# Two-layer transformer decoder: latent attention, integer-weight feed-forward, causal attention, low-rank expert mixture

A Trainium2 kernel in Tile, and a series of changes to it. Each change is traced through the code, then its result is given.

The kernel keeps 1024 tokens in `x` as eight tiles of 128 and runs four stages, each closed by a `layernorm` that, except in the last stage, also refreshes the transposed copy `xT`. Both attention stages loop over 16 head pairs and delay each output product by one step through `pending`, so the softmax of one step overlaps the transposes of the one before. In the second layer `seven` forms the q, k and v projections as seven block products that accumulate in the PSUM tags `b0`, `b1` and `b2`, and a list `todo` spreads the projections of pair j + 1 and the output product of pair j - 1 over eight score steps. TensorE multiplies and transposes, ScalarE applies functions and copies, VectorE reduces and empties PSUM, GpSimd forms operand sums, and loads go out from the sync queue. Tile orders all accesses, and a tile whose tag has no free slot waits at its first write for an earlier tile of that tag to be released.

## The inputs

The reference program's inputs, by name, type and shape:

~~~text
L0_attn_hidden_size: float32 [4, 256, 512]
L0_attn_Wq_c: float32 [192, 512]
L0_attn_bq_c: float32 [192]
L0_attn_Wq_up: float32 [6144, 192]
L0_attn_bq_up: float32 [6144]
L0_attn_Wkv_c: float32 [128, 512]
L0_attn_bkv_c: float32 [128]
L0_attn_Wkv_up: float32 [8192, 64]
L0_attn_bkv_up: float32 [8192]
L0_attn_Wo: float32 [512, 128]
L0_attn_bo: float32 [512]
L0_ffn_gate_wq: int32 [1376, 512]
L0_ffn_up_wq: int32 [1376, 512]
L0_ffn_down_wq: int32 [512, 1376]
L0_ffn_gate_scale: float32 [1376]
L0_ffn_up_scale: float32 [1376]
L0_ffn_down_scale: float32 [512]
L1_attn_wq: float32 [512, 6144]
L1_attn_wkv: float32 [512, 8256]
L1_attn_wo: float32 [4096, 512]
L1_ffn_W: float32 [512, 512]
L1_ffn_b: float32 [512]
L1_ffn_Wq: float32 [256, 512]
L1_ffn_Wk: float32 [256, 512]
L1_ffn_A: float32 [8, 16, 512]
L1_ffn_Bm: float32 [8, 512, 16]
~~~

## The kernel

This version passes the check below.

~~~python
import math
from contextlib import ExitStack, contextmanager
import concourse.bass as bass
import concourse.tile as tile
from concourse import mybir
from concourse._compat import with_exitstack
from concourse.masks import make_identity
F32 = mybir.dt.float32
I32 = mybir.dt.int32
AF = mybir.ActivationFunctionType
ALU = mybir.AluOpType
AX = mybir.AxisListType
PSUM = bass.MemoryType.PSUM
P = 128
B, S, D = 4, 256, 512
N = B * S
NT = N // P
DC = D // P
NH = 32
GH = 4
NG = NH // GH
DN, DR, DV = 128, 64, 128
RQ, RKV = 192, 64
RQ2 = RQ // 2
I = 1376
IW = [min(P, I - c) for c in range(0, I, P)]
NI = len(IW)
E, DK, R = 8, 32, 16
EPS = 1e-5
NEG = -1e30
QSCALE = 1.0 / math.sqrt(DN + DR)
@with_exitstack
def tile_decoder2(ctx: ExitStack, tc: tile.TileContext, a: dict, out: bass.AP):
    nc = tc.nc
    const = ctx.enter_context(tc.tile_pool(name="const", bufs=1))
    small = ctx.enter_context(tc.tile_pool(name="small", bufs=4))
    ps = {}
    @contextmanager
    def banks(name, **bufs):
        with tc.tile_pool(name=name, bufs=1, space=PSUM) as pool:
            ps["pool"], ps["bufs"] = pool, bufs
            yield
    def bank(tag, shape=(P, 512)):
        return ps["pool"].tile(list(shape), F32, tag=tag, name=f"ps_{tag}", bufs=ps["bufs"][tag])
    def wload(tag, shape, src):
        t = wts.tile(shape, F32, tag=tag, name=f"w_{tag}")
        nc.sync.dma_start(out=t, in_=src)
        return t
    def mm(o, pairs):
        for i, (l, r) in enumerate(pairs):
            nc.tensor.matmul(o, l, r, start=(i == 0), stop=(i == len(pairs) - 1))
    ident = const.tile([P, P], F32, name="ident")
    make_identity(nc, ident)
    mask = const.tile([P, 2, P], F32, name="mask")
    nc.gpsimd.memset(mask, 0.0)
    nc.gpsimd.affine_select(
        out=mask, in_=mask, pattern=[[0, 2], [-1, P]], compare_op=ALU.is_ge,
        fill=NEG, base=0, channel_multiplier=1,
    )
    x = const.tile([P, NT, D], F32, name="x")
    xT = const.tile([P, DC, N], F32, name="xT")
    fb = const.tile([P, D], F32, name="fb")
    gsc = const.tile([P, NI], F32, name="gsc")
    usc = const.tile([P, NI], F32, name="usc")
    def layernorm(t, transposed=True):
        xt = x[:, t, :]
        st = small.tile([P, 6], F32, name="st")
        nc.vector.bn_stats(st, xt)
        mv = small.tile([P, 2], F32, name="mv")
        nc.vector.bn_aggr(mv, st)
        ve = small.tile([P, 1], F32, name="ve")
        nc.vector.tensor_scalar(ve, mv[:, 1:2], EPS, None, ALU.add)
        sd = small.tile([P, 1], F32, name="sd")
        nc.scalar.activation(sd, ve, AF.Sqrt)
        rs = small.tile([P, 1], F32, name="rs")
        nc.vector.reciprocal(rs, sd)
        nc.vector.tensor_scalar(xt, xt, mv[:, 0:1], rs, ALU.subtract, ALU.mult)
        if transposed:
            tp = bank("t", (P, DC, P))
            for d in range(DC):
                nc.tensor.transpose(tp[:, d, :], x[:, t, d * P:(d + 1) * P], ident)
            nc.vector.tensor_copy(xT[:, :, t * P:(t + 1) * P], tp)
    NP = NH // 2
    FP = 4
    LW = DR + RKV + 1
    ps0 = ExitStack()
    ps0.enter_context(banks("ps0", p=2, s=2, t=2, o=2))
    with tc.tile_pool(name="l0", bufs=1) as l0, tc.tile_pool(name="l0b", bufs=2) as l0b:
        wkn = l0.tile([P, NH, RKV + 1], F32, name="wkn")
        nc.sync.dma_start(out=wkn, in_=a["wkn"])
        wm = l0.tile([RQ2 + 1, 2, NH, LW], F32, name="wm")
        def load_qn(g):
            t = l0b.tile([P, GH, RQ + 1], F32, tag="wqn", name="wqn", bufs=3)
            nc.sync.dma_start(out=t, in_=a["wqn"][:, g * GH:(g + 1) * GH, :])
            return t
        wqc = l0.tile([P, DC, RQ], F32, name="wqc")
        wkvc = l0.tile([P, DC, DR + RKV], F32, name="wkvc")
        cb = l0.tile([P, 3], F32, name="cb")
        wvl = l0.tile([P, NP, DV], F32, name="wvl")
        bv = l0.tile([P, NH], F32, name="bv")
        wo0 = l0.tile([P, D], F32, name="wo0")
        for g in range(NG):
            wqn = load_qn(g)
            if g == 1:
                nc.sync.dma_start(out=wqc, in_=a["wqc"])
                nc.sync.dma_start(out=wkvc, in_=a["wkvc"])
                nc.sync.dma_start(out=cb[:RQ2, 0:2], in_=a["bqc"])
                nc.sync.dma_start(out=cb[:, 2:3], in_=a["bkvc"])
            if g >= 4:
                nc.sync.dma_start(out=xT[:, g - 4, :], in_=a["xT"][:, g - 4, :])
            heads = slice(g * GH, (g + 1) * GH)
            for m in range(2):
                rows_m = RQ2 + m
                pj = bank("p", (P, GH, RKV + 1))
                for hh in range(GH):
                    mm(pj[:rows_m, hh, :], [
                        (wqn[:, hh, m * RQ2:m * RQ2 + rows_m], wkn[:, g * GH + hh, :])
                    ])
                if m == 0:
                    nc.scalar.copy(wm[:rows_m, m, heads, DR:], pj[:rows_m])
                else:
                    nc.vector.tensor_copy(wm[:rows_m, m, heads, DR:], pj[:rows_m])
        nc.sync.dma_start(out=wm[:RQ2, 0, :, :DR], in_=a["wqr0"])
        nc.sync.dma_start(out=wm[:, 1, :, :DR], in_=a["wqr1"])
        nc.sync.dma_start(out=bv, in_=a["bv"])
        nc.sync.dma_start(out=wvl, in_=a["wvl"])
        nc.sync.dma_start(out=x, in_=a["x"])
        bo = l0.tile([P, D], F32, name="bo")
        nc.sync.dma_start(out=bo, in_=a["rows"][:, 0, :])
        nc.sync.dma_start(out=fb, in_=a["rows"][:, 2, :])
        nc.sync.dma_start(out=wo0, in_=a["wo0"])
        nc.sync.dma_start(out=gsc, in_=a["gsc"])
        nc.sync.dma_start(out=usc, in_=a["usc"])
        qcT = l0.tile([RQ2 + 1, 2, N], F32, name="qcT")
        kT = l0.tile([P, N], F32, name="kT")
        cN = l0.tile([P, NT, RKV], F32, name="cN")
        nc.vector.memset(qcT[RQ2:RQ2 + 1, 1, :], 1.0)
        for hf in range(2):
            cols = bass.ts(hf, 512)
            for m in range(2):
                pj = bank("p")
                mm(pj[:RQ2], [(wqc[:, c, m * RQ2:(m + 1) * RQ2], xT[:, c, cols]) for c in range(DC)])
                nc.vector.tensor_scalar(qcT[:RQ2, m, cols], pj[:RQ2], cb[:RQ2, m:m + 1], None, ALU.add)
            pj = bank("p")
            mm(pj, [(wkvc[:, c, :], xT[:, c, cols]) for c in range(DC)])
            nc.vector.tensor_scalar(kT[:, cols], pj, cb[:, 2:3], None, ALU.add)
        qh = {}
        def q_unit(h, hf):
            if h not in qh:
                qh[h] = l0b.tile([P, N], F32, tag=f"qh{h % 2}", name=f"qh{h}")
            cols = bass.ts(hf, 512)
            pj = bank("p")
            mm(pj, [
                (wm[:RQ2, 0, h, :P], qcT[:RQ2, 0, cols]),
                (wm[:, 1, h, :P], qcT[:, 1, cols]),
            ])
            nc.scalar.activation(qh[h][:, cols], pj, AF.Copy, scale=QSCALE)
        for u in [(h, hf) for h in range(2) for hf in range(2)]:
            q_unit(*u)
        beta = l0.tile([P, NT, NH], F32, name="beta")
        for t in range(NT):
            toks = bass.ts(t, P)
            pj = bank("p", (P, NH))
            mm(pj, [
                (qcT[:RQ2, 0, toks], wm[:RQ2, 0, :, P]),
                (qcT[:, 1, toks], wm[:, 1, :, P]),
            ])
            nc.scalar.activation(beta[:, t, :], pj, AF.Copy, scale=QSCALE)
        for t in range(NT):
            tp = bank("t", (P, P))
            nc.tensor.transpose(tp, kT[:, bass.ts(t, P)], ident)
            nc.vector.tensor_copy(cN[:, t, :], tp[:, DR:])
        for t in range(NT):
            nc.gpsimd.tensor_tensor(x[:, t, :], x[:, t, :], bo, ALU.add)
        bvs = l0.tile([P, 1], F32, name="bvs")
        nc.vector.tensor_reduce(bvs, bv, AX.X, ALU.add)
        oacc = l0.tile([P, N], F32, name="oacc")
        def scores0(j, b):
            keys = bass.ts(b, S)
            scs = []
            for h in (2 * j, 2 * j + 1):
                sc = bank("s", (P, 2, S))
                for qt in range(2):
                    mm(sc[:, qt, :], [(qh[h][:, bass.ts(2 * b + qt, P)], kT[:, keys])])
                scs.append(sc)
            nmx = small.tile([P, 2, 2], F32, name="nmx")
            for i, sc in enumerate(scs):
                nc.vector.tensor_reduce(nmx[:, i, :], sc, AX.X, ALU.max, negate=True)
            be = beta[:, 2 * b:2 * b + 2, 2 * j:2 * j + 2].rearrange("p t h -> p h t")
            nmb = small.tile([P, 2, 2], F32, name="nmb")
            nc.vector.tensor_tensor(nmb, nmx, be, ALU.subtract)
            bias = small.tile([P, 2, 2], F32, name="ebias")
            nc.vector.tensor_tensor(bias, nmb, be, ALU.add)
            pr = l0b.tile([P, 2, 2, S], F32, tag="pr", name="pr")
            sm = small.tile([P, 2, 2], F32, name="sm")
            for i, sc in enumerate(scs):
                for qt in range(2):
                    nc.scalar.activation(
                        pr[:, i, qt, :], sc[:, qt, :], AF.Exp, bias=bias[:, i, qt:qt + 1],
                        accum_out=sm[:, i, qt:qt + 1],
                    )
            return pr, sm
        def softmax0(pr, sm):
            rc = small.tile([P, 2, 2], F32, name="rc")
            for i in range(2):
                nc.vector.reciprocal(rc[:, i, :], sm[:, i, :])
                for qt in range(2):
                    nc.vector.tensor_scalar(
                        pr[:, i, qt, :], pr[:, i, qt, :], rc[:, i, qt:qt + 1], None, ALU.mult
                    )
            return pr
        def transposes0(pr):
            pTs = []
            for i in range(2):
                tp = bank("t", (P, 2, S))
                for kt in range(2):
                    for qt in range(2):
                        nc.tensor.transpose(
                            tp[:, kt, qt * P:(qt + 1) * P], pr[:, i, qt, kt * P:(kt + 1) * P], ident
                        )
                pT = l0b.tile([P, 2, S], F32, tag=f"pT{i}", name=f"pT{i}")
                nc.vector.tensor_copy(pT, tp)
                pTs.append(pT)
            return pTs
        pc = {}
        def output0(j, b, pTs):
            if j not in pc:
                pc[j] = l0b.tile([P, N], F32, tag="pc", name=f"pc{j}", bufs=2 * FP)
            po = bank("o", (P, S))
            for kt in range(2):
                for i in range(2):
                    nc.tensor.matmul(
                        po[i * RKV:(i + 1) * RKV, :], cN[:, 2 * b + kt, :], pTs[i][:, kt, :],
                        start=(kt == 0), stop=(kt == 1),
                    )
            nc.scalar.copy(pc[j][:, bass.ts(b, S)], po)
        def value_unit(j0, hf):
            cols = bass.ts(hf, 512)
            pj = bank("p")
            mm(pj, [(wvl[:, j, :], pc[j][:, cols]) for j in range(j0, j0 + FP)])
            if j0 == 0:
                nc.vector.tensor_scalar(oacc[:, cols], pj, bvs, None, ALU.add)
            else:
                nc.vector.tensor_tensor(oacc[:, cols], pj, oacc[:, cols], ALU.add)
        pending, flush = None, []
        for j in range(NP):
            todo = [(h, hf) for h in (2 * j + 2, 2 * j + 3) for hf in range(2)] if j + 1 < NP else []
            for b in range(B):
                pr, sm = scores0(j, b)
                if pending:
                    pTs = transposes0(pending[2])
                if todo:
                    q_unit(*todo.pop(0))
                if flush and b >= 2:
                    value_unit(*flush.pop(0))
                if pending:
                    output0(pending[0], pending[1], pTs)
                pending = (j, b, softmax0(pr, sm))
            if j % FP == FP - 1:
                flush += [(j + 1 - FP, hf) for hf in range(2)]
        output0(pending[0], pending[1], transposes0(pending[2]))
        for u in flush:
            value_unit(*u)
        for t in range(NT):
            pj = bank("p")
            mm(pj, [(oacc[:, t * P:(t + 1) * P], wo0)])
            nc.vector.tensor_tensor(x[:, t, :], pj, x[:, t, :], ALU.add)
            layernorm(t)
    wts = ctx.enter_context(tc.tile_pool(name="wts", bufs=2))
    def load_pair(tag, name, j):
        g, c0 = j // 2, (j % 2) * 2 * DN
        return wload(tag, [P, DC, 2 * DN], a[name][g, :, :, c0:c0 + 2 * DN])
    def load_v(g):
        t = wts.tile([P, DC, GH * DV], F32, tag="wc", name="w_wc", bufs=1)
        nc.sync.dma_start(out=t, in_=a["wv1"][g])
        return t
    with tc.tile_pool(name="f0", bufs=1) as f0, tc.tile_pool(name="f0b", bufs=2) as f0b:
        dsc = f0.tile([P, D], F32, name="dsc")
        nc.sync.dma_start(out=dsc, in_=a["rows"][:, 1, :])
        wd = f0.tile([P, NI, D], F32, name="wd")
        hT = [f0.tile([P, N], F32, tag=f"hT{c}", name=f"hT{c}") for c in range(NI)]
        def load_int(dst, src, w, name, shape):
            wi = f0b.tile(shape, I32, tag="wi" + name, name="wi" + name)
            nc.sync.dma_start(out=wi[:w], in_=src)
            nc.gpsimd.tensor_copy(dst, wi[:w])
        def load_gu(c):
            w, got = IW[c], []
            for name in ("wg", "wu"):
                wf = f0b.tile([P, DC, w], F32, tag=name, name=name)
                src = a[name][:, c * DC * P:c * DC * P + DC * w].rearrange("p (d i) -> p d i", d=DC)
                load_int(wf, src, P, name, [P, DC, w])
                got.append(wf)
            return got
        ahead = load_gu(0)
        for c, w in enumerate(IW):
            wg, wu = ahead
            if c + 1 < NI:
                ahead = load_gu(c + 1)
            load_int(wd[:w, c, :], a["wd"][c * P:c * P + w, :], w, "wd", [P, D])
            for hf in range(2):
                cols = bass.ts(hf, 512)
                pg = bank("p")
                mm(pg[:w], [(wg[:, d, :], xT[:, d, cols]) for d in range(DC)])
                pu = bank("s")
                mm(pu[:w], [(wu[:, d, :], xT[:, d, cols]) for d in range(DC)])
                sg = f0b.tile([P, 512], F32, name="sg")
                nc.scalar.activation(sg[:w], pg[:w], AF.Silu, scale=gsc[:w, c:c + 1])
                nc.vector.scalar_tensor_tensor(
                    hT[c][:w, cols], pu[:w], usc[:w, c:c + 1], sg[:w], ALU.mult, ALU.mult
                )
        wq, wk, wv, wo = {0: load_pair("wa", "wq1", 0)}, {0: load_pair("wb", "wk1", 0)}, {0: load_v(0)}, {}
        for t in range(NT):
            po = bank("o")
            mm(po, [(hT[c][:w, t * P:(t + 1) * P], wd[:w, c, :]) for c, w in enumerate(IW)])
            y = f0b.tile([P, D], F32, name="y")
            nc.vector.tensor_tensor(y, po, dsc, ALU.mult)
            nc.gpsimd.tensor_tensor(x[:, t, :], x[:, t, :], y, ALU.add)
            layernorm(t)
    ps0.close()
    HN = N // 2
    with banks("ps1", b0=1, b1=1, b2=1, q=1, s=2, t=1, o=1), \
            tc.tile_pool(name="l1", bufs=2) as l1, tc.tile_pool(name="l1x", bufs=1) as l1x:
        qn, kn, v, att = {}, {}, {}, {}
        def xblock(k, m):
            return xT[:, 2 * k:2 * k + 2, m * HN:(m + 1) * HN]
        def xcomb(name, l, r):
            t = l1x.tile([P, 2, HN], F32, name=name)
            nc.vector.tensor_tensor(t, l, r, ALU.subtract)
            return t
        t3 = xcomb("t3", xblock(1, 1), xblock(0, 1))
        t1 = xblock(0, 1)
        nc.vector.tensor_tensor(t1, t1, xblock(0, 0), ALU.subtract)
        t2 = xcomb("t2", xblock(1, 1), t1)
        t4 = xcomb("t4", xblock(1, 0), t2)
        right = (xblock(0, 0), t2, xblock(1, 0), t3, t1, t4, xblock(1, 1))
        def left(w, n, tag, bufs):
            l11, l12 = w[:, 0:2, 0:n], w[:, 2:4, 0:n]
            l21, l22 = w[:, 0:2, n:2 * n], w[:, 2:4, n:2 * n]
            c = l1.tile([P, 4, 2, n], F32, tag=tag, name=f"c_{tag}", bufs=bufs)
            s1, s2, s3, s4 = (c[:, i] for i in range(4))
            nc.gpsimd.tensor_tensor(s1, l21, l22, ALU.add)
            nc.gpsimd.tensor_tensor(s2, s1, l11, ALU.subtract)
            nc.gpsimd.tensor_tensor(s3, l11, l21, ALU.subtract)
            nc.gpsimd.tensor_tensor(s4, l12, s2, ALU.subtract)
            return (l11, s2, l12, s3, s1, l22, s4)
        def seven(multiply, shape, dst, scale=1.0):
            st = {}
            def tmp(name):
                t = l1.tile([P, *shape], F32, tag=name, name=name)
                st[name] = t
                return t
            def product(i, tag, first):
                if first:
                    st[tag] = bank(tag, (P, *shape))
                multiply(i, st[tag], first)
                return st[tag]
            def plus(out, acc, other):
                nc.vector.scalar_tensor_tensor(out, acc, scale, st[other], ALU.mult, ALU.add)
            return [
                lambda: nc.scalar.activation(tmp("p1"), product(0, "b0", True), AF.Copy, scale=scale),
                lambda: plus(tmp("u2"), product(1, "b1", True), "p1"),
                lambda: nc.scalar.activation(dst(0, 0), product(2, "b0", False), AF.Copy, scale=scale),
                lambda: plus(tmp("u3"), product(3, "b1", False), "p1"),
                lambda: plus(dst(1, 1), product(4, "b2", True), "u3"),
                lambda: plus(dst(1, 0), product(5, "b1", False), "p1"),
                lambda: plus(dst(0, 1), product(6, "b2", False), "u2"),
            ]
        def qk_units(j):
            if j >= NP:
                return []
            units = []
            for w, tag, store, scale in ((wq, "cq", qn, QSCALE), (wk, "ck", kn, 1.0)):
                lhs = left(w[j], DN, tag, 1)
                for n in range(2):
                    store[2 * j + n] = l1.tile([P, N], F32, tag=f"{tag}o{n}", name=f"{tag}{2 * j + n}")
                def multiply(i, acc, first, lhs=lhs):
                    for k in range(2):
                        nc.tensor.matmul(
                            acc, lhs[i][:, k, :], right[i][:, k, :],
                            start=first and k == 0, stop=k == 1, skip_group_check=True,
                        )
                def dst(n, m, store=store):
                    return store[2 * j + n][:, m * HN:(m + 1) * HN]
                units += seven(multiply, (HN,), dst, scale)
            return units
        def v_units(g):
            if g >= NG:
                return []
            n = 2 * DV
            lhs = left(wv[g], n, "cv", 1)
            v[g] = l1.tile([P, NT, GH * DV], F32, tag="v", name=f"v{g}")
            units = []
            for t0 in (0, 2):
                def multiply(i, acc, first, t0=t0):
                    for tt in range(2):
                        for k in range(2):
                            nc.tensor.matmul(
                                acc[:, tt, :], right[i][:, k, (t0 + tt) * P:(t0 + tt + 1) * P],
                                lhs[i][:, k, :], start=first and tt == 0 and k == 0,
                                stop=k == 1, skip_group_check=True,
                            )
                def dst(nn, m, t0=t0):
                    return v[g][:, 4 * m + t0:4 * m + t0 + 2, nn * n:(nn + 1) * n]
                units += seven(multiply, (2, n), dst)
            return units
        def o_unit(j, t):
            pj = bank("q")
            mm(pj, [(att[j][:, i, t * P:(t + 1) * P], wo[j][:, i, :]) for i in range(2)])
            nc.vector.tensor_tensor(x[:, t, :], pj, x[:, t, :], ALU.add)
        def scores1(h, b):
            sc = bank("s", (P, 3, P))
            q0, q1 = bass.ts(2 * b, P), bass.ts(2 * b + 1, P)
            mm(sc[:, 0, :], [(qn[h][:, q0], kn[h][:, q0])])
            mm(sc[:, 1:3, :], [(qn[h][:, q1], kn[h][:, b * S:(b + 1) * S])])
            diag = sc[:, 0:3:2, :]
            nc.vector.tensor_tensor(diag, diag, mask, ALU.add)
            nmx = small.tile([P, 2], F32, name="nmx")
            parts = (slice(0, 1), slice(1, 3))
            for qt, pt in enumerate(parts):
                nc.vector.tensor_reduce(nmx[:, qt:qt + 1], sc[:, pt, :], AX.XY, ALU.max, negate=True)
            pr = l1.tile([P, 3, P], F32, tag="pr", name="pr", bufs=3)
            sm = small.tile([P, 2], F32, name="sm")
            for qt, pt in enumerate(parts):
                nc.scalar.activation(
                    pr[:, pt, :], sc[:, pt, :], AF.Exp, bias=nmx[:, qt:qt + 1],
                    accum_out=sm[:, qt:qt + 1],
                )
            return pr, sm
        def softmax1(pr, sm):
            rc = small.tile([P, 2], F32, name="rc")
            nc.vector.reciprocal(rc, sm)
            for qt, pt in enumerate((slice(0, 1), slice(1, 3))):
                nc.vector.tensor_scalar(pr[:, pt, :], pr[:, pt, :], rc[:, qt:qt + 1], None, ALU.mult)
            return pr
        def transposes1(pr):
            tp = bank("t", (P, 3, P))
            for i in range(3):
                nc.tensor.transpose(tp[:, i, :], pr[:, i, :], ident)
            pT = l1.tile([P, 3, P], F32, tag="pT", name="pT")
            nc.vector.tensor_copy(pT, tp)
            return pT
        def output1(h, b, pT):
            j, (g, hh) = h // 2, divmod(h, GH)
            if j not in att:
                att[j] = l1.tile([P, 2, N], F32, tag="att", name=f"att{j}")
            hv = slice(hh * DV, (hh + 1) * DV)
            po = bank("o", (P, S))
            nc.tensor.matmul(po, v[g][:, 2 * b, hv], pT[:, 0:2, :], start=True, stop=False)
            nc.tensor.matmul(po[:, P:], v[g][:, 2 * b + 1, hv], pT[:, 2, :], start=False, stop=True)
            nc.scalar.copy(att[j][:, h % 2, b * S:(b + 1) * S], po)
        def merged(*lists):
            keyed = [((i + 0.5) / len(us), n, u) for n, us in enumerate(lists) for i, u in enumerate(us)]
            return [u for _, _, u in sorted(keyed, key=lambda e: e[:2])]
        for u in qk_units(0) + v_units(0):
            u()
        pending, v_todo = None, []
        for j in range(NP):
            if j + 1 < NP:
                wq[j + 1], wk[j + 1] = load_pair("wa", "wq1", j + 1), load_pair("wb", "wk1", j + 1)
            wo[j] = wload("wd", [P, 2, D], a["wo1"][j // 2, :, 2 * (j % 2):2 * (j % 2) + 2, :])
            if j % 2 == 0:
                if j // 2 + 1 < NG:
                    wv[j // 2 + 1] = load_v(j // 2 + 1)
                v_todo = v_units(j // 2 + 1)
            nv = len(v_todo) if j % 2 else len(v_todo) // 2
            o_todo = [lambda t=t: o_unit(j - 1, t) for t in range(NT)] if j else []
            todo = merged(qk_units(j + 1) + v_todo[:nv], o_todo)
            v_todo = v_todo[nv:]
            for i in range(2 * B):
                h, b = 2 * j + i // B, i % B
                now = todo[len(todo) * i // (2 * B):len(todo) * (i + 1) // (2 * B)]
                pr, sm = scores1(h, b)
                for u in now[:len(now) // 2]:
                    u()
                if pending:
                    pT = transposes1(pending[2])
                for u in now[len(now) // 2:]:
                    u()
                if pending:
                    output1(pending[0], pending[1], pT)
                pending = (h, b, softmax1(pr, sm))
        output1(pending[0], pending[1], transposes1(pending[2]))
        wf = wts.tile([P, DC, D], F32, tag="wc", name="wf", bufs=1)
        nc.sync.dma_start(out=wf, in_=a["wf"])
        wqk = wts.tile([P, DC, 2 * E * DK], F32, tag="we", name="wqk", bufs=1)
        nc.sync.dma_start(out=wqk, in_=a["wqk"])
        wA = wload("wa", [P, DC, E * R], a["wA"])
        wB = wload("wd", [P, D], a["wB"])
        for t in range(NT):
            o_unit(NP - 1, t)
            layernorm(t)
    with banks("ps2", p=2, s=2, t=2, o=2), tc.tile_pool(name="f1", bufs=2) as f1:
        iscale = 1.0 / math.sqrt(DK)
        for t in range(NT):
            cols = bass.ts(t, P)
            xts = [xT[:, d, cols] for d in range(DC)]
            pqk = bank("p", (P, 2, E * DK))
            mm(pqk, [(xts[d], wqk[:, d, :]) for d in range(DC)])
            qs = f1.tile([P, E * DK], F32, name="qs")
            nc.scalar.copy(qs, pqk[:, 0, :])
            qk = f1.tile([P, E, DK], F32, name="qk")
            nc.vector.tensor_tensor(qk.rearrange("p e d -> p (e d)"), pqk[:, 1, :], qs, ALU.mult)
            se = small.tile([P, E], F32, name="se")
            nc.vector.tensor_reduce(se, qk, AX.X, ALU.add)
            nmx = small.tile([P, 1], F32, name="nmx1")
            nc.vector.tensor_reduce(nmx, se, AX.X, ALU.max, negate=True)
            nms = small.tile([P, 1], F32, name="nms")
            nc.vector.tensor_scalar(nms, nmx, iscale, None, ALU.mult)
            we = small.tile([P, E], F32, name="we")
            sm = small.tile([P, 1], F32, name="sm1")
            nc.scalar.activation(we, se, AF.Exp, bias=nms, scale=iscale, accum_out=sm)
            rc = small.tile([P, 1], F32, name="rc1")
            nc.vector.reciprocal(rc, sm)
            wn = small.tile([P, E], F32, name="wn")
            nc.vector.tensor_scalar(wn, we, rc, None, ALU.mult)
            ph = bank("s", (P, E, R))
            mm(ph, [(xts[d], wA[:, d, :]) for d in range(DC)])
            hw = f1.tile([P, E, R], F32, name="hw")
            nc.vector.tensor_tensor(hw, ph, wn.unsqueeze(2).to_broadcast([P, E, R]), ALU.mult)
            tp = bank("t", (P, P))
            nc.tensor.transpose(tp, hw.rearrange("p e r -> p (e r)"), ident)
            hwT = f1.tile([P, P], F32, name="hwT")
            nc.vector.tensor_copy(hwT, tp)
            po = bank("o")
            mm(po, [(xts[d], wf[:, d, :]) for d in range(DC)] + [(hwT, wB)])
            nc.gpsimd.tensor_tensor(x[:, t, :], x[:, t, :], fb, ALU.add)
            nc.vector.tensor_tensor(x[:, t, :], po, x[:, t, :], ALU.add)
            layernorm(t, transposed=False)
            nc.sync.dma_start(out=out[t * P:(t + 1) * P, :], in_=x[:, t, :])
def _layouts(i):
    import numpy as np
    def chunks(w):
        return w.reshape(-1, P, w.shape[1]).transpose(1, 0, 2)
    def groups(w):
        return w.reshape(DC, P, NG, GH * DN).transpose(2, 1, 0, 3)
    def int_chunks(w):
        wt = chunks(w.T)
        return np.concatenate([wt[:, :, c * P:c * P + n].reshape(P, -1) for c, n in enumerate(IW)], axis=1)
    def columns(s):
        full = np.zeros((NI * P,), s.dtype)
        full[:I] = s
        return full.reshape(NI, P).T
    i = {k: np.asarray(v) for k, v in i.items()}
    x = i["L0_attn_hidden_size"].reshape(N, D)
    kvc = i["L0_attn_Wkv_c"]
    bkvc = i["L0_attn_bkv_c"]
    q = np.concatenate([i["L0_attn_Wq_up"], i["L0_attn_bq_up"][:, None]], axis=1)
    q = q.reshape(NH, DN + DR, RQ + 1)
    qr = q[:, DN:].transpose(2, 0, 1)
    kv = np.concatenate([i["L0_attn_Wkv_up"], i["L0_attn_bkv_up"][:, None]], axis=1)
    kv = kv.reshape(NH, DN + DV, RKV + 1)
    wkv = i["L1_attn_wkv"]
    o = {
        "x": x.reshape(NT, P, D).transpose(1, 0, 2),
        "xT": chunks(x.T),
        "wqc": chunks(i["L0_attn_Wq_c"].T),
        "bqc": i["L0_attn_bq_c"].reshape(2, RQ2).T,
        "wkvc": chunks(np.concatenate([kvc[RKV:], kvc[:RKV]], axis=0).T),
        "bkvc": np.concatenate([bkvc[RKV:], bkvc[:RKV]])[:, None],
        "wqn": q[:, :DN].transpose(1, 0, 2),
        "wqr0": qr[:RQ2],
        "wqr1": qr[RQ2:],
        "wkn": kv[:, :DN].transpose(1, 0, 2),
        "wvl": kv[:, DN:, :RKV].reshape(NH // 2, 2, DV, RKV).transpose(1, 3, 0, 2).reshape(P, NH // 2, DV),
        "bv": kv[:, DN:, RKV].T,
        "wo0": i["L0_attn_Wo"].T,
        "rows": np.broadcast_to(
            np.stack([i["L0_attn_bo"], i["L0_ffn_down_scale"], i["L1_ffn_b"]]), (P, 3, D)
        ),
        "wg": int_chunks(i["L0_ffn_gate_wq"]),
        "wu": int_chunks(i["L0_ffn_up_wq"]),
        "wd": i["L0_ffn_down_wq"].T,
        "gsc": columns(i["L0_ffn_gate_scale"]),
        "usc": columns(i["L0_ffn_up_scale"]),
        "wq1": groups(i["L1_attn_wq"].reshape(D, NH, DN + DR)[:, :, :DN]),
        "wk1": groups(wkv[:, :NH * DN]),
        "wv1": groups(wkv[:, NH * DN:NH * (DN + DV)]),
        "wo1": i["L1_attn_wo"].reshape(NG, GH, DV, D).transpose(0, 2, 1, 3),
        "wf": chunks(i["L1_ffn_W"].T),
        "wqk": chunks(np.concatenate([i["L1_ffn_Wq"], i["L1_ffn_Wk"]], axis=0).T),
        "wA": chunks(i["L1_ffn_A"].reshape(E * R, D).T),
        "wB": i["L1_ffn_Bm"].transpose(0, 2, 1).reshape(E * R, D),
    }
    return {k: np.ascontiguousarray(v) for k, v in o.items()}
def kernel(**inputs):
    import concourse.bacc as bacc
    from concourse.bass_utils import run_bass_kernel_spmd
    nc = bacc.Bacc("TRN2", target_bir_lowering=False, num_devices=1)
    arrays, args = {}, {}
    for name, v in _layouts(inputs).items():
        arrays[f"in_{name}"] = v
        args[name] = nc.dram_tensor(
            f"in_{name}", v.shape, mybir.dt.from_np(v.dtype), kind="ExternalInput"
        ).ap()
    out = nc.dram_tensor("out_0", (N, D), F32, kind="ExternalOutput").ap()
    with tile.TileContext(nc) as tc:
        tile_decoder2(tc, args, out)
    r = run_bass_kernel_spmd(nc, [arrays], core_ids=[0])
    return r.results[0]["out_0"].reshape(B, S, D)
~~~

## The check

Each version is built for the chip and then run in the instruction-level simulator with its race detector on. The run must end, and the outputs must be finite and agree with the reference within bounds. A version can fail by a data race (a PSUM bank conflict among them), a semaphore race, a deadlock, NaN or inf, wrong values, a read of memory that it has not written, or a refusal by the build. The simulator fills memory that was never written with NaN and refuses most reads of bytes that still belong to an earlier tile. Tile gives a tile its slot at its first write; tiles of one tag take their slots in the order in which the code first writes them, while other ready work may be reordered; a deadlock over slots is found when the kernel is built.

## Change 1, to the kernel above

~~~diff
--- before.py
+++ after.py
@@ -127,7 +127,6 @@
         nc.sync.dma_start(out=x, in_=a["x"])
         bo = l0.tile([P, D], F32, name="bo")
         nc.sync.dma_start(out=bo, in_=a["rows"][:, 0, :])
-        nc.sync.dma_start(out=fb, in_=a["rows"][:, 2, :])
         nc.sync.dma_start(out=wo0, in_=a["wo0"])
         nc.sync.dma_start(out=gsc, in_=a["gsc"])
         nc.sync.dma_start(out=usc, in_=a["usc"])
@@ -403,8 +402,62 @@
                     return v[g][:, 4 * m + t0:4 * m + t0 + 2, nn * n:(nn + 1) * n]
                 units += seven(multiply, (2, n), dst)
             return units
+        def o_units(j):
+            if j < 0:
+                return None, []
+            n, lhs, rhs, units = D // 2, [], [], []
+            def combine():
+                l11, l12, l21, l22 = (
+                    att[j][:, k, m * HN:(m + 1) * HN] for m in range(2) for k in range(2)
+                )
+                r11, r12, r21, r22 = (wo[j][:, k, m * n:(m + 1) * n] for k in range(2) for m in range(2))
+                sc = l1.tile([P, 4, HN], F32, tag="co", name="co", bufs=1)
+                s1, s2, s3, s4 = (sc[:, i] for i in range(4))
+                nc.gpsimd.tensor_tensor(s1, l21, l22, ALU.add)
+                nc.gpsimd.tensor_tensor(s2, s1, l11, ALU.subtract)
+                nc.gpsimd.tensor_tensor(s3, l11, l21, ALU.subtract)
+                nc.gpsimd.tensor_tensor(s4, l12, s2, ALU.subtract)
+                tc4 = l1.tile([P, 4, n], F32, tag="ct", name="ct", bufs=1)
+                u1, u2, u3, u4 = (tc4[:, i] for i in range(4))
+                nc.gpsimd.tensor_tensor(u1, r12, r11, ALU.subtract)
+                nc.gpsimd.tensor_tensor(u2, r22, u1, ALU.subtract)
+                nc.gpsimd.tensor_tensor(u3, r22, r12, ALU.subtract)
+                nc.gpsimd.tensor_tensor(u4, r21, u2, ALU.subtract)
+                lhs.extend((l11, s2, l12, s3, s1, l22, s4))
+                rhs.extend((r11, u2, r21, u3, u1, u4, r22))
+            for t0 in (0, 2):
+                st = {}
+                xb = [[x[:, 4 * m + t0:4 * m + t0 + 2, k * n:(k + 1) * n] for k in range(2)] for m in range(2)]
+                def product(i, tag, first, t0=t0, st=st):
+                    if first:
+                        st[tag] = bank(tag, (P, 2, n))
+                    for tt in range(2):
+                        nc.tensor.matmul(
+                            st[tag][:, tt, :], lhs[i][:, (t0 + tt) * P:(t0 + tt + 1) * P], rhs[i],
+                            start=first and tt == 0, stop=True, skip_group_check=True,
+                        )
+                    return st[tag]
+                def plus(m, k, *args, xb=xb, product=product):
+                    acc = product(*args)
+                    nc.vector.tensor_tensor(xb[m][k], acc, xb[m][k], ALU.add)
+                def first(xb=xb, product=product):
+                    p1 = l1.tile([P, 2, n], F32, tag="p1", name="p1", bufs=1)
+                    nc.scalar.copy(p1, product(0, "b0", True))
+                    for m, k in ((0, 1), (1, 1), (1, 0)):
+                        nc.gpsimd.tensor_tensor(xb[m][k], xb[m][k], p1, ALU.add)
+                steps = [
+                    first,
+                    lambda plus=plus: plus(0, 1, 1, "b1", True),
+                    lambda plus=plus: plus(0, 0, 2, "b0", False),
+                    lambda plus=plus: plus(1, 1, 3, "b1", False),
+                    lambda plus=plus: plus(1, 1, 4, "b2", True),
+                    lambda plus=plus: plus(1, 0, 5, "b1", False),
+                    lambda plus=plus: plus(0, 1, 6, "b2", False),
+                ]
+                units += steps
+            return combine, [lambda u=units[i:i + 2]: [f() for f in u] for i in range(0, len(units), 2)]
         def o_unit(j, t):
-            pj = bank("q")
+            pj = bank(f"b{t % 3}")
             mm(pj, [(att[j][:, i, t * P:(t + 1) * P], wo[j][:, i, :]) for i in range(2)])
             nc.vector.tensor_tensor(x[:, t, :], pj, x[:, t, :], ALU.add)
         def scores1(h, b):
@@ -463,8 +516,9 @@
                     wv[j // 2 + 1] = load_v(j // 2 + 1)
                 v_todo = v_units(j // 2 + 1)
             nv = len(v_todo) if j % 2 else len(v_todo) // 2
-            o_todo = [lambda t=t: o_unit(j - 1, t) for t in range(NT)] if j else []
-            todo = merged(qk_units(j + 1) + v_todo[:nv], o_todo)
+            q_todo = qk_units(j + 1)
+            combine, o_todo = o_units(j - 1)
+            todo = q_todo[:7] + o_todo + q_todo[7:] + v_todo[:nv]
             v_todo = v_todo[nv:]
             for i in range(2 * B):
                 h, b = 2 * j + i // B, i % B
~~~

The load of `fb` is removed, and the per-token `o_unit` calls in the pair loop are replaced by a seven-product scheme, `o_units`, with its operand sums in `combine`. Two things are to be checked: whether `fb` is written before the `ps2` loop adds it to `x`, and whether `lhs` and `rhs` are filled before `product` indexes them.

`fb = const.tile([P, D], F32, name="fb")` stays, and the `ps2` loop still adds `fb` to `x`. The deleted `nc.sync.dma_start(out=fb, in_=a["rows"][:, 2, :])` was its load, so that read has no writer. This is a fault, but it lies in the last loop of the code.

`lhs` and `rhs` start empty and are filled inside `combine`. The pair loop binds `combine` but never calls it, so `lhs[i]` in `product` would index an empty list.

One line comes before both. `qk_units(0)` has run `tmp("p1")`, which asks pool `l1` for tag `p1` with the pool's `bufs=2`. At j = 1 `todo` has 28 entries, and entry 7, reached at i = 2, begins with `first`. Its opening line is `p1 = l1.tile([P, 2, n], F32, tag="p1", name="p1", bufs=1)`. Tiles of one tag in a pool share one set of slots, so a count of 1 contradicts the 2, and the build stops there before `product(0, "b0", True)` is evaluated.

Verdict: the build refuses it.

Result: the version was refused by the build.

~~~text
AssertionError: In a pool, same tags must have the same bufs, align_bytes and offset, but bufs 1 != 2 or align_bytes 32 != 32 or offset None != None for p1
  line 651, in kernel: tile_decoder2(tc, args, out)
  line 528, in tile_decoder2: u()
  line 458, in <lambda>: return combine, [lambda u=units[i:i + 2]: [f() for f in u] for i in range(0, len(units), 2)]
  line 444, in first: p1 = l1.tile([P, 2, n], F32, tag="p1", name="p1", bufs=1)
~~~

## Change 2, to the kernel above

~~~diff
--- before.py
+++ after.py
@@ -482,10 +482,10 @@
         output1(pending[0], pending[1], transposes1(pending[2]))
         wf = wts.tile([P, DC, D], F32, tag="wc", name="wf", bufs=1)
         nc.sync.dma_start(out=wf, in_=a["wf"])
-        wqk = wts.tile([P, DC, 2 * E * DK], F32, tag="we", name="wqk", bufs=1)
-        nc.sync.dma_start(out=wqk, in_=a["wqk"])
+        wqk = [wload("wb", [P, 2, 2 * E * DK], a["wqk"][:, 2 * k:2 * k + 2, :]) for k in range(2)]
         wA = wload("wa", [P, DC, E * R], a["wA"])
         wB = wload("wd", [P, D], a["wB"])
+        fb = wload("wd", [P, D], a["rows"][:, 2, :])
         for t in range(NT):
             o_unit(NP - 1, t)
             layernorm(t)
@@ -495,7 +495,7 @@
             cols = bass.ts(t, P)
             xts = [xT[:, d, cols] for d in range(DC)]
             pqk = bank("p", (P, 2, E * DK))
-            mm(pqk, [(xts[d], wqk[:, d, :]) for d in range(DC)])
+            mm(pqk, [(xts[d], wqk[d // 2][:, d % 2, :]) for d in range(DC)])
             qs = f1.tile([P, E * DK], F32, name="qs")
             nc.scalar.copy(qs, pqk[:, 0, :])
             qk = f1.tile([P, E, DK], F32, name="qk")
~~~

The single `wqk` tile becomes two half tiles under tag `wb`, and `fb` is loaded again late under tag `wd`. Two things are to be checked: whether `wqk[d // 2][:, d % 2, :]` names the weights that `wqk[:, d, :]` named, and whether the `wd` slot that `fb` needs is freed by `o_unit(NP - 1, t)` calls that do not wait on `fb`.

`a["wqk"]` has `DC` = 4 chunks of 512 columns, and half `k` loads chunks 2k and 2k + 1. For d = 0, 1, 2, 3 the index `wqk[d // 2][:, d % 2, :]` names half 0 chunk 0, half 0 chunk 1, half 1 chunk 0 and half 1 chunk 1, which are chunks 0 to 3 in order. A half is 2 × 512 × 4 = 4096 B per partition, the size of a `wk1` tile. The two `wb` slots last held `wk[14]` and `wk[15]`, whose readers ran at j = 13 and j = 14.

The two `wd` slots last held `wo[14]` and `wo[15]`. `o_unit(14, t)` ran at j = 15, so `wB` takes the first slot. `fb` takes the second once the eight `o_unit(NP - 1, t)` calls have read `wo[15]`. Those calls use `att[15]`, `x` and bank `q`, and the `layernorm(t)` between them uses `x` and bank `t`; the DMAs coded behind the load are the output stores. The wait ends, and the name `fb` in `ps2` is this loaded tile.

Verdict: it passes the check.

Result: the version passed the check.

## Change 3, on top of change 2

~~~diff
--- before.py
+++ after.py
@@ -59,7 +59,6 @@
     )
     x = const.tile([P, NT, D], F32, name="x")
     xT = const.tile([P, DC, N], F32, name="xT")
-    fb = const.tile([P, D], F32, name="fb")
     gsc = const.tile([P, NI], F32, name="gsc")
     usc = const.tile([P, NI], F32, name="usc")
     def layernorm(t, transposed=True):
@@ -127,7 +126,6 @@
         nc.sync.dma_start(out=x, in_=a["x"])
         bo = l0.tile([P, D], F32, name="bo")
         nc.sync.dma_start(out=bo, in_=a["rows"][:, 0, :])
-        nc.sync.dma_start(out=fb, in_=a["rows"][:, 2, :])
         nc.sync.dma_start(out=wo0, in_=a["wo0"])
         nc.sync.dma_start(out=gsc, in_=a["gsc"])
         nc.sync.dma_start(out=usc, in_=a["usc"])
@@ -318,7 +316,7 @@
             layernorm(t)
     ps0.close()
     HN = N // 2
-    with banks("ps1", b0=1, b1=1, b2=1, q=1, s=2, t=1, o=1), \
+    with banks("ps1", b0=1, b1=1, b2=1, s=2, t=2, o=1), \
             tc.tile_pool(name="l1", bufs=2) as l1, tc.tile_pool(name="l1x", bufs=1) as l1x:
         qn, kn, v, att = {}, {}, {}, {}
         def xblock(k, m):
@@ -346,7 +344,7 @@
         def seven(multiply, shape, dst, scale=1.0):
             st = {}
             def tmp(name):
-                t = l1.tile([P, *shape], F32, tag=name, name=name)
+                t = l1.tile([P, *shape], F32, tag=name, name=name, bufs=1)
                 st[name] = t
                 return t
             def product(i, tag, first):
@@ -403,8 +401,60 @@
                     return v[g][:, 4 * m + t0:4 * m + t0 + 2, nn * n:(nn + 1) * n]
                 units += seven(multiply, (2, n), dst)
             return units
+        def o_units(j):
+            if j < 0:
+                return []
+            n = D // 2
+            l11, l12, l21, l22 = (att[j][:, k, m * HN:(m + 1) * HN] for m in range(2) for k in range(2))
+            r11, r12, r21, r22 = (wo[j][:, k, m * n:(m + 1) * n] for k in range(2) for m in range(2))
+            sc = l1.tile([P, 4, HN], F32, tag="co", name="co", bufs=1)
+            s1, s2, s3, s4 = (sc[:, i] for i in range(4))
+            nc.gpsimd.tensor_tensor(s1, l21, l22, ALU.add)
+            nc.gpsimd.tensor_tensor(s2, s1, l11, ALU.subtract)
+            nc.gpsimd.tensor_tensor(s3, l11, l21, ALU.subtract)
+            nc.gpsimd.tensor_tensor(s4, l12, s2, ALU.subtract)
+            tc4 = l1.tile([P, 4, n], F32, tag="ct", name="ct", bufs=1)
+            u1, u2, u3, u4 = (tc4[:, i] for i in range(4))
+            nc.gpsimd.tensor_tensor(u1, r12, r11, ALU.subtract)
+            nc.gpsimd.tensor_tensor(u2, r22, u1, ALU.subtract)
+            nc.gpsimd.tensor_tensor(u3, r22, r12, ALU.subtract)
+            nc.gpsimd.tensor_tensor(u4, r21, u2, ALU.subtract)
+            lhs = (l11, s2, l12, s3, s1, l22, s4)
+            rhs = (r11, u2, r21, u3, u1, u4, r22)
+            units = []
+            for t0 in (0, 2):
+                st = {}
+                xb = [[x[:, 4 * m + t0:4 * m + t0 + 2, k * n:(k + 1) * n] for k in range(2)] for m in range(2)]
+                def product(i, tag, first, t0=t0, st=st):
+                    if first:
+                        st[tag] = bank(tag, (P, 2, n))
+                    for tt in range(2):
+                        nc.tensor.matmul(
+                            st[tag][:, tt, :], lhs[i][:, (t0 + tt) * P:(t0 + tt + 1) * P], rhs[i],
+                            start=first and tt == 0, stop=True, skip_group_check=True,
+                        )
+                    return st[tag]
+                def plus(m, k, *args, xb=xb, product=product):
+                    acc = product(*args)
+                    nc.vector.tensor_tensor(xb[m][k], acc, xb[m][k], ALU.add)
+                def first(xb=xb, product=product):
+                    p1 = l1.tile([P, 2, n], F32, tag="p1", name="p1", bufs=1)
+                    nc.scalar.copy(p1, product(0, "b0", True))
+                    for m, k in ((0, 1), (1, 1), (1, 0)):
+                        nc.gpsimd.tensor_tensor(xb[m][k], xb[m][k], p1, ALU.add)
+                steps = [
+                    first,
+                    lambda plus=plus: plus(0, 1, 1, "b1", True),
+                    lambda plus=plus: plus(0, 0, 2, "b0", False),
+                    lambda plus=plus: plus(1, 1, 3, "b1", False),
+                    lambda plus=plus: plus(1, 1, 4, "b2", True),
+                    lambda plus=plus: plus(1, 0, 5, "b1", False),
+                    lambda plus=plus: plus(0, 1, 6, "b2", False),
+                ]
+                units += steps
+            return [lambda u=units[i:i + 2]: [f() for f in u] for i in range(0, len(units), 2)]
         def o_unit(j, t):
-            pj = bank("q")
+            pj = bank(f"b{t % 3}")
             mm(pj, [(att[j][:, i, t * P:(t + 1) * P], wo[j][:, i, :]) for i in range(2)])
             nc.vector.tensor_tensor(x[:, t, :], pj, x[:, t, :], ALU.add)
         def scores1(h, b):
@@ -448,9 +498,6 @@
             nc.tensor.matmul(po, v[g][:, 2 * b, hv], pT[:, 0:2, :], start=True, stop=False)
             nc.tensor.matmul(po[:, P:], v[g][:, 2 * b + 1, hv], pT[:, 2, :], start=False, stop=True)
             nc.scalar.copy(att[j][:, h % 2, b * S:(b + 1) * S], po)
-        def merged(*lists):
-            keyed = [((i + 0.5) / len(us), n, u) for n, us in enumerate(lists) for i, u in enumerate(us)]
-            return [u for _, _, u in sorted(keyed, key=lambda e: e[:2])]
         for u in qk_units(0) + v_units(0):
             u()
         pending, v_todo = None, []
@@ -463,8 +510,8 @@
                     wv[j // 2 + 1] = load_v(j // 2 + 1)
                 v_todo = v_units(j // 2 + 1)
             nv = len(v_todo) if j % 2 else len(v_todo) // 2
-            o_todo = [lambda t=t: o_unit(j - 1, t) for t in range(NT)] if j else []
-            todo = merged(qk_units(j + 1) + v_todo[:nv], o_todo)
+            q_todo = qk_units(j + 1)
+            todo = q_todo[:7] + o_units(j - 1) + q_todo[7:] + v_todo[:nv]
             v_todo = v_todo[nv:]
             for i in range(2 * B):
                 h, b = 2 * j + i // B, i % B
~~~

The early `fb` goes, tag `q` gives its bank to `t`, `seven` temporaries get one slot, and a seven-product `o_units` replaces the loop's `o_unit` calls. Two things are to be checked: whether `p1`, shared by `seven` and `o_units`, is read for the last time before its next first write, and whether `att[j - 1]` is fully written when `o_units(j - 1)` emits its sums.

`tmp("p1")` and `first` both ask pool `l1` for `p1` with `bufs=1`, 2048 B per partition each. In a `seven`, step 0 writes it and steps 1, 3 and 5 read it; in `first`, three GpSimd adds read it. `todo` holds a whole `seven` in `q_todo[:7]`, then all of `o_units`, then whole `seven`s again, so each last read is coded before the next first write.

`att[0]` is filled by `output1`, one step behind `scores1`. After j = 0 `pending` holds h = 1, b = 3, and `output1` for it runs at j = 1, i = 0, writing `att[0][:, 1, 768:1024]`. `o_units(0)` emits its sums in `todo = q_todo[:7] + o_units(j - 1) + q_todo[7:] + v_todo[:nv]`, ahead of `for i in range(2 * B):`. Its first sum, `nc.gpsimd.tensor_tensor(s1, l21, l22, ALU.add)`, reads `l22`, which is `att[0][:, 1, 512:1024]`. Tile orders it behind writes coded earlier, so columns 768 to 1023 are read while their bytes still belong to an earlier tile. A chip would add that stale data.

Verdict: it reads memory that it has not written, or goes out of bounds.

Result: the version read memory that it had not written, or went out of bounds.

~~~text
RuntimeError: Attempt to read data for sbuf tensor att0_4737 (id: 822) accessed memory that's potentially conflicting with
  - pc13_3092 (line 226, id: 506)
~~~

## Change 4, to the kernel above

~~~diff
--- before.py
+++ after.py
@@ -403,8 +403,62 @@
                     return v[g][:, 4 * m + t0:4 * m + t0 + 2, nn * n:(nn + 1) * n]
                 units += seven(multiply, (2, n), dst)
             return units
+        def o_units(j):
+            if j < 0:
+                return None, []
+            n, lhs, rhs, units = D // 2, [], [], []
+            def combine():
+                l11, l12, l21, l22 = (
+                    att[j][:, k, m * HN:(m + 1) * HN] for m in range(2) for k in range(2)
+                )
+                r11, r12, r21, r22 = (wo[j][:, k, m * n:(m + 1) * n] for k in range(2) for m in range(2))
+                sc = l1.tile([P, 4, HN], F32, tag="co", name="co", bufs=1)
+                s1, s2, s3, s4 = (sc[:, i] for i in range(4))
+                nc.gpsimd.tensor_tensor(s1, l21, l22, ALU.add)
+                nc.gpsimd.tensor_tensor(s2, s1, l11, ALU.subtract)
+                nc.gpsimd.tensor_tensor(s3, l11, l21, ALU.subtract)
+                nc.gpsimd.tensor_tensor(s4, l12, s2, ALU.subtract)
+                tc4 = l1.tile([P, 4, n], F32, tag="ct", name="ct", bufs=1)
+                u1, u2, u3, u4 = (tc4[:, i] for i in range(4))
+                nc.gpsimd.tensor_tensor(u1, r12, r11, ALU.subtract)
+                nc.gpsimd.tensor_tensor(u2, r22, u1, ALU.subtract)
+                nc.gpsimd.tensor_tensor(u3, r22, r12, ALU.subtract)
+                nc.gpsimd.tensor_tensor(u4, r21, u2, ALU.subtract)
+                lhs.extend((l11, s2, l12, s3, s1, l22, s4))
+                rhs.extend((r11, u2, r21, u3, u1, u4, r22))
+            for t0 in (0, 2):
+                st = {}
+                xb = [[x[:, 4 * m + t0:4 * m + t0 + 2, k * n:(k + 1) * n] for k in range(2)] for m in range(2)]
+                def product(i, tag, first, t0=t0, st=st):
+                    if first:
+                        st[tag] = bank(tag, (P, 2, n))
+                    for tt in range(2):
+                        nc.tensor.matmul(
+                            st[tag][:, tt, :], lhs[i][:, (t0 + tt) * P:(t0 + tt + 1) * P], rhs[i],
+                            start=first and tt == 0, stop=True, skip_group_check=True,
+                        )
+                    return st[tag]
+                def plus(m, k, *args, xb=xb, product=product):
+                    acc = product(*args)
+                    nc.vector.tensor_tensor(xb[m][k], acc, xb[m][k], ALU.add)
+                def first(xb=xb, product=product):
+                    p1 = l1.tile([P, 2, n], F32, tag="p1", name="p1", bufs=1)
+                    nc.scalar.copy(p1, product(0, "b0", True))
+                    for m, k in ((0, 1), (1, 1), (1, 0)):
+                        nc.gpsimd.tensor_tensor(xb[m][k], xb[m][k], p1, ALU.add)
+                steps = [
+                    first,
+                    lambda plus=plus: plus(0, 1, 1, "b1", True),
+                    lambda plus=plus: plus(0, 0, 2, "b0", False),
+                    lambda plus=plus: plus(1, 1, 3, "b1", False),
+                    lambda plus=plus: plus(1, 1, 4, "b2", True),
+                    lambda plus=plus: plus(1, 0, 5, "b1", False),
+                    lambda plus=plus: plus(0, 1, 6, "b2", False),
+                ]
+                units += steps
+            return combine, [lambda u=units[i:i + 2]: [f() for f in u] for i in range(0, len(units), 2)]
         def o_unit(j, t):
-            pj = bank("q")
+            pj = bank(f"b{t % 3}")
             mm(pj, [(att[j][:, i, t * P:(t + 1) * P], wo[j][:, i, :]) for i in range(2)])
             nc.vector.tensor_tensor(x[:, t, :], pj, x[:, t, :], ALU.add)
         def scores1(h, b):
~~~

A function `o_units` is defined, and `o_unit` takes its accumulator from `b0`, `b1` and `b2` in turn instead of `q`. Two things are to be checked: whether `o_unit` tiles that `merged` places between the steps of a `seven` can get their single-slot banks without a circular wait, and whether defining `o_units` leaves the emitted instructions otherwise unchanged.

A `seven` uses `b0` for products 0 and 2, `b1` for 1, 3 and 5, and `b2` for 4 and 6. With 21 steps and 8 calls, `merged` puts t = 0, on `b0`, between products 0 and 1, and t = 1, on `b1`, between products 3 and 4. Each waits for the `seven` tile ahead of it in its tag. Releasing `b0` takes product 2 and its copy; releasing `b1` takes product 5 and its add with `p1`. These steps use banks already held and nothing of `o_unit`, so they can go ahead. A `seven` in turn waits for no `o_unit` tiles but those coded earlier, which need `att`, `wo` and `x`. No circle closes.

Every such tile fills one 2 KiB bank, so the whole-bank clearing that the Trainium skill describes in "PSUM — Partial Sum Buffer" reaches no other open group.

`def o_units(j)` binds a function whose body runs on a call. The loop still builds `o_todo` from `o_unit(j - 1, t)`, so the remaining instructions stay as they were.

Verdict: it passes the check.

Result: the version passed the check.

## Change 5, to the kernel above

~~~diff
--- before.py
+++ after.py
@@ -346,7 +346,7 @@
         def seven(multiply, shape, dst, scale=1.0):
             st = {}
             def tmp(name):
-                t = l1.tile([P, *shape], F32, tag=name, name=name)
+                t = l1.tile([P, *shape], F32, tag=name, name=name, bufs=1)
                 st[name] = t
                 return t
             def product(i, tag, first):
~~~

The temporaries `p1`, `u2` and `u3` made by `tmp` in `seven` go from two slots each to one. Two things are to be checked: whether every reader of a `seven`'s temporaries comes before the next `seven` first writes the same tag, and whether `merged` and the `v_todo` split keep the steps of each `seven` together and in order.

In each `seven`, step 0 writes `p1` and steps 1, 3 and 5 read it; step 1 writes `u2` and step 6 reads it; step 3 writes `u3` and step 4 reads it. The next `seven` writes these tags at its own steps 0, 1 and 3, all coded after the earlier step 6. With one slot each write waits for the earlier readers. Those readers use `b1` and `b2` tiles that come first in their tags, and take nothing from the later `seven`, so every wait points back in the code and ends.

`merged` sorts on `(i + 0.5) / len(us)`, which rises with `i`, so each list keeps its order. An `o_unit` may fall between two steps, but it uses bank `q`, `att`, `wo` and `x`. `qk_units` gives seven steps for q, then seven for k. `v_units` gives 14 at even j up to 12 and none at j = 14; up to j = 13 `nv` is 7 at even j and the remaining 7 at odd j, so the cut falls between two `seven`s. The slices `now` cover `todo` in order, so one `seven` is emitted completely before the next begins.

Verdict: it passes the check.

Result: the version passed the check.

## Change 6, on top of change 4

~~~diff
--- before.py
+++ after.py
@@ -59,7 +59,6 @@
     )
     x = const.tile([P, NT, D], F32, name="x")
     xT = const.tile([P, DC, N], F32, name="xT")
-    fb = const.tile([P, D], F32, name="fb")
     gsc = const.tile([P, NI], F32, name="gsc")
     usc = const.tile([P, NI], F32, name="usc")
     def layernorm(t, transposed=True):
@@ -127,7 +126,6 @@
         nc.sync.dma_start(out=x, in_=a["x"])
         bo = l0.tile([P, D], F32, name="bo")
         nc.sync.dma_start(out=bo, in_=a["rows"][:, 0, :])
-        nc.sync.dma_start(out=fb, in_=a["rows"][:, 2, :])
         nc.sync.dma_start(out=wo0, in_=a["wo0"])
         nc.sync.dma_start(out=gsc, in_=a["gsc"])
         nc.sync.dma_start(out=usc, in_=a["usc"])
@@ -318,7 +316,7 @@
             layernorm(t)
     ps0.close()
     HN = N // 2
-    with banks("ps1", b0=1, b1=1, b2=1, q=1, s=2, t=1, o=1), \
+    with banks("ps1", b0=1, b1=1, b2=1, s=2, t=2, o=1), \
             tc.tile_pool(name="l1", bufs=2) as l1, tc.tile_pool(name="l1x", bufs=1) as l1x:
         qn, kn, v, att = {}, {}, {}, {}
         def xblock(k, m):
@@ -502,9 +500,6 @@
             nc.tensor.matmul(po, v[g][:, 2 * b, hv], pT[:, 0:2, :], start=True, stop=False)
             nc.tensor.matmul(po[:, P:], v[g][:, 2 * b + 1, hv], pT[:, 2, :], start=False, stop=True)
             nc.scalar.copy(att[j][:, h % 2, b * S:(b + 1) * S], po)
-        def merged(*lists):
-            keyed = [((i + 0.5) / len(us), n, u) for n, us in enumerate(lists) for i, u in enumerate(us)]
-            return [u for _, _, u in sorted(keyed, key=lambda e: e[:2])]
         for u in qk_units(0) + v_units(0):
             u()
         pending, v_todo = None, []
@@ -517,11 +512,14 @@
                     wv[j // 2 + 1] = load_v(j // 2 + 1)
                 v_todo = v_units(j // 2 + 1)
             nv = len(v_todo) if j % 2 else len(v_todo) // 2
-            o_todo = [lambda t=t: o_unit(j - 1, t) for t in range(NT)] if j else []
-            todo = merged(qk_units(j + 1) + v_todo[:nv], o_todo)
+            q_todo = qk_units(j + 1)
+            combine, o_todo = o_units(j - 1)
+            todo = q_todo[:7] + o_todo + q_todo[7:] + v_todo[:nv]
             v_todo = v_todo[nv:]
             for i in range(2 * B):
                 h, b = 2 * j + i // B, i % B
+                if i == 1 and combine:
+                    combine()
                 now = todo[len(todo) * i // (2 * B):len(todo) * (i + 1) // (2 * B)]
                 pr, sm = scores1(h, b)
                 for u in now[:len(now) // 2]:
@@ -536,10 +534,10 @@
         output1(pending[0], pending[1], transposes1(pending[2]))
         wf = wts.tile([P, DC, D], F32, tag="wc", name="wf", bufs=1)
         nc.sync.dma_start(out=wf, in_=a["wf"])
-        wqk = wts.tile([P, DC, 2 * E * DK], F32, tag="we", name="wqk", bufs=1)
-        nc.sync.dma_start(out=wqk, in_=a["wqk"])
+        wqk = [wload("wb", [P, 2, 2 * E * DK], a["wqk"][:, 2 * k:2 * k + 2, :]) for k in range(2)]
         wA = wload("wa", [P, DC, E * R], a["wA"])
         wB = wload("wd", [P, D], a["wB"])
+        fb = wload("wd", [P, D], a["rows"][:, 2, :])
         for t in range(NT):
             o_unit(NP - 1, t)
             layernorm(t)
@@ -549,7 +547,7 @@
             cols = bass.ts(t, P)
             xts = [xT[:, d, cols] for d in range(DC)]
             pqk = bank("p", (P, 2, E * DK))
-            mm(pqk, [(xts[d], wqk[:, d, :]) for d in range(DC)])
+            mm(pqk, [(xts[d], wqk[d // 2][:, d % 2, :]) for d in range(DC)])
             qs = f1.tile([P, E * DK], F32, name="qs")
             nc.scalar.copy(qs, pqk[:, 0, :])
             qk = f1.tile([P, E, DK], F32, name="qk")
~~~

The pair loop now uses `o_units`, with `combine` called at `i == 1`; `fb` and `wqk` move to shared `wts` tags, and `q`'s bank goes to `t`. Two things are to be checked: whether `combine` follows the last write of `att[j - 1]` and precedes every `o_todo` step, and whether pool `l1` can hold `co`, `ct` and a `p1` requested with differing `bufs`.

At j ≥ 1, `pending` enters with head 2j - 1, b = 3, and `output1` for it runs at i = 0, writing the last 256 columns of `att[j - 1]`. `combine()` is called at i = 1, ahead of that step's units. With 28 entries in `todo` the first `o_todo` entry is number 7, reached at i = 2; at j = 14 there are 21 entries and it comes at i = 3; at j = 15 the 7 entries start at i = 1, after the call. The first place holds.

`co` is 4 × 512 × 4 = 8192 B and `ct` is 4096 B per partition, and each tag is always asked for with `bufs=1`. `p1` differs. `tmp` calls `l1.tile([P, *shape], F32, tag=name, name=name)`, and `l1` was made with `bufs=2`, so `qk_units(0)` sets two slots for `p1`. At j = 1, i = 2, `first` runs `p1 = l1.tile([P, 2, n], F32, tag="p1", name="p1", bufs=1)`. One tag in one pool has one slot count, and 1 is not 2, so the build refuses this call.

Verdict: the build refuses it.

Result: the version was refused by the build.

~~~text
AssertionError: In a pool, same tags must have the same bufs, align_bytes and offset, but bufs 1 != 2 or align_bytes 32 != 32 or offset None != None for p1
  line 649, in kernel: tile_decoder2(tc, args, out)
  line 526, in tile_decoder2: u()
  line 457, in <lambda>: return combine, [lambda u=units[i:i + 2]: [f() for f in u] for i in range(0, len(units), 2)]
  line 443, in first: p1 = l1.tile([P, 2, n], F32, tag="p1", name="p1", bufs=1)
~~~

## Change 7, on top of change 4

~~~diff
--- before.py
+++ after.py
@@ -127,7 +127,6 @@
         nc.sync.dma_start(out=x, in_=a["x"])
         bo = l0.tile([P, D], F32, name="bo")
         nc.sync.dma_start(out=bo, in_=a["rows"][:, 0, :])
-        nc.sync.dma_start(out=fb, in_=a["rows"][:, 2, :])
         nc.sync.dma_start(out=wo0, in_=a["wo0"])
         nc.sync.dma_start(out=gsc, in_=a["gsc"])
         nc.sync.dma_start(out=usc, in_=a["usc"])
@@ -318,7 +317,7 @@
             layernorm(t)
     ps0.close()
     HN = N // 2
-    with banks("ps1", b0=1, b1=1, b2=1, q=1, s=2, t=1, o=1), \
+    with banks("ps1", b0=1, b1=1, b2=1, s=2, t=2, o=1), \
             tc.tile_pool(name="l1", bufs=2) as l1, tc.tile_pool(name="l1x", bufs=1) as l1x:
         qn, kn, v, att = {}, {}, {}, {}
         def xblock(k, m):
@@ -346,7 +345,7 @@
         def seven(multiply, shape, dst, scale=1.0):
             st = {}
             def tmp(name):
-                t = l1.tile([P, *shape], F32, tag=name, name=name)
+                t = l1.tile([P, *shape], F32, tag=name, name=name, bufs=1)
                 st[name] = t
                 return t
             def product(i, tag, first):
@@ -405,27 +404,25 @@
             return units
         def o_units(j):
             if j < 0:
-                return None, []
-            n, lhs, rhs, units = D // 2, [], [], []
-            def combine():
-                l11, l12, l21, l22 = (
-                    att[j][:, k, m * HN:(m + 1) * HN] for m in range(2) for k in range(2)
-                )
-                r11, r12, r21, r22 = (wo[j][:, k, m * n:(m + 1) * n] for k in range(2) for m in range(2))
-                sc = l1.tile([P, 4, HN], F32, tag="co", name="co", bufs=1)
-                s1, s2, s3, s4 = (sc[:, i] for i in range(4))
-                nc.gpsimd.tensor_tensor(s1, l21, l22, ALU.add)
-                nc.gpsimd.tensor_tensor(s2, s1, l11, ALU.subtract)
-                nc.gpsimd.tensor_tensor(s3, l11, l21, ALU.subtract)
-                nc.gpsimd.tensor_tensor(s4, l12, s2, ALU.subtract)
-                tc4 = l1.tile([P, 4, n], F32, tag="ct", name="ct", bufs=1)
-                u1, u2, u3, u4 = (tc4[:, i] for i in range(4))
-                nc.gpsimd.tensor_tensor(u1, r12, r11, ALU.subtract)
-                nc.gpsimd.tensor_tensor(u2, r22, u1, ALU.subtract)
-                nc.gpsimd.tensor_tensor(u3, r22, r12, ALU.subtract)
-                nc.gpsimd.tensor_tensor(u4, r21, u2, ALU.subtract)
-                lhs.extend((l11, s2, l12, s3, s1, l22, s4))
-                rhs.extend((r11, u2, r21, u3, u1, u4, r22))
+                return []
+            n = D // 2
+            l11, l12, l21, l22 = (att[j][:, k, m * HN:(m + 1) * HN] for m in range(2) for k in range(2))
+            r11, r12, r21, r22 = (wo[j][:, k, m * n:(m + 1) * n] for k in range(2) for m in range(2))
+            sc = l1.tile([P, 4, HN], F32, tag="co", name="co", bufs=1)
+            s1, s2, s3, s4 = (sc[:, i] for i in range(4))
+            nc.gpsimd.tensor_tensor(s1, l21, l22, ALU.add)
+            nc.gpsimd.tensor_tensor(s2, s1, l11, ALU.subtract)
+            nc.gpsimd.tensor_tensor(s3, l11, l21, ALU.subtract)
+            nc.gpsimd.tensor_tensor(s4, l12, s2, ALU.subtract)
+            tc4 = l1.tile([P, 4, n], F32, tag="ct", name="ct", bufs=1)
+            u1, u2, u3, u4 = (tc4[:, i] for i in range(4))
+            nc.gpsimd.tensor_tensor(u1, r12, r11, ALU.subtract)
+            nc.gpsimd.tensor_tensor(u2, r22, u1, ALU.subtract)
+            nc.gpsimd.tensor_tensor(u3, r22, r12, ALU.subtract)
+            nc.gpsimd.tensor_tensor(u4, r21, u2, ALU.subtract)
+            lhs = (l11, s2, l12, s3, s1, l22, s4)
+            rhs = (r11, u2, r21, u3, u1, u4, r22)
+            units = []
             for t0 in (0, 2):
                 st = {}
                 xb = [[x[:, 4 * m + t0:4 * m + t0 + 2, k * n:(k + 1) * n] for k in range(2)] for m in range(2)]
@@ -456,7 +453,7 @@
                     lambda plus=plus: plus(0, 1, 6, "b2", False),
                 ]
                 units += steps
-            return combine, [lambda u=units[i:i + 2]: [f() for f in u] for i in range(0, len(units), 2)]
+            return [lambda u=units[i:i + 2]: [f() for f in u] for i in range(0, len(units), 2)]
         def o_unit(j, t):
             pj = bank(f"b{t % 3}")
             mm(pj, [(att[j][:, i, t * P:(t + 1) * P], wo[j][:, i, :]) for i in range(2)])
@@ -517,8 +514,8 @@
                     wv[j // 2 + 1] = load_v(j // 2 + 1)
                 v_todo = v_units(j // 2 + 1)
             nv = len(v_todo) if j % 2 else len(v_todo) // 2
-            o_todo = [lambda t=t: o_unit(j - 1, t) for t in range(NT)] if j else []
-            todo = merged(qk_units(j + 1) + v_todo[:nv], o_todo)
+            q_todo = qk_units(j + 1)
+            todo = q_todo[:7] + o_units(j - 1) + q_todo[7:] + v_todo[:nv]
             v_todo = v_todo[nv:]
             for i in range(2 * B):
                 h, b = 2 * j + i // B, i % B
@@ -536,10 +533,10 @@
         output1(pending[0], pending[1], transposes1(pending[2]))
         wf = wts.tile([P, DC, D], F32, tag="wc", name="wf", bufs=1)
         nc.sync.dma_start(out=wf, in_=a["wf"])
-        wqk = wts.tile([P, DC, 2 * E * DK], F32, tag="we", name="wqk", bufs=1)
-        nc.sync.dma_start(out=wqk, in_=a["wqk"])
+        wqk = [wload("wb", [P, 2, 2 * E * DK], a["wqk"][:, 2 * k:2 * k + 2, :]) for k in range(2)]
         wA = wload("wa", [P, DC, E * R], a["wA"])
         wB = wload("wd", [P, D], a["wB"])
+        fb = wload("wd", [P, D], a["rows"][:, 2, :])
         for t in range(NT):
             o_unit(NP - 1, t)
             layernorm(t)
@@ -549,7 +546,7 @@
             cols = bass.ts(t, P)
             xts = [xT[:, d, cols] for d in range(DC)]
             pqk = bank("p", (P, 2, E * DK))
-            mm(pqk, [(xts[d], wqk[:, d, :]) for d in range(DC)])
+            mm(pqk, [(xts[d], wqk[d // 2][:, d % 2, :]) for d in range(DC)])
             qs = f1.tile([P, E * DK], F32, name="qs")
             nc.scalar.copy(qs, pqk[:, 0, :])
             qk = f1.tile([P, E, DK], F32, name="qk")
~~~

`combine` is inlined into `o_units`, which the pair loop now calls while building `todo`; `seven` temporaries get one slot, and `fb` and `wqk` load late under shared tags. Two things are to be checked: whether all of `att[j - 1]` has been written where `o_units(j - 1)` emits its sums, and whether the `fb` read in the `ps2` loop is the tile loaded under `wd`.

`output1` runs one step behind `scores1`. At the end of j = 0 the last step has i = 7, so `pending` is h = 1, b = 3, and the 256 columns `att[0][:, 1, 768:1024]` are not written yet. Their copy, `nc.scalar.copy(att[j][:, h % 2, b * S:(b + 1) * S], po)`, is emitted at j = 1, i = 0. But `todo = q_todo[:7] + o_units(j - 1) + q_todo[7:] + v_todo[:nv]` stands before that loop, and the inlined sums are emitted as `o_units(0)` is called. `nc.gpsimd.tensor_tensor(s1, l21, l22, ALU.add)` takes `l22` = `att[0][:, 1, 512:1024]`. Tile makes it wait for the copy of b = 2, coded earlier, while the copy of b = 3 becomes a write after this read. Half of `l22` is therefore read as bytes that an earlier tile left, which on a chip would be stale data.

`fb = wload("wd", [P, D], a["rows"][:, 2, :])` rebinds the name before the `ps2` loop, so the bias add reads the loaded tile and that place holds. The read of `att[0]` is what stops the version.

Verdict: it reads memory that it has not written, or goes out of bounds.

Result: the version read memory that it had not written, or went out of bounds.

~~~text
RuntimeError: Attempt to read data for sbuf tensor att0_4738 (id: 822) accessed memory that's potentially conflicting with
  - pc13_3093 (line 227, id: 506)
~~~
